# A change to a kernel

A Trainium2 kernel in raw Bass. Each change is traced through the code before it is run; then its result is given, and at the end why.

## The kernel

This version passes the check below. Parts that the changes do not touch are left out, as marked.

~~~python
from contextlib import ExitStack
import numpy as np
import concourse.bass as bass
from concourse import mybir
F32 = mybir.dt.float32
I32 = mybir.dt.int32
U32 = mybir.dt.uint32
BF16 = mybir.dt.bfloat16
F32R = mybir.dt.float32r
ALU = mybir.AluOpType
ACT = mybir.ActivationFunctionType
AX = mybir.AxisListType.X
P = 128
NB = 16
NT = 32
PHASES = (0, 7)
NEG = -1e30
TW = 11036
# ... lines 19 to 23 left out
L0F = [("gk", 16), ("gb", 16), ("w1", 1024), ("w3", 1024), ("w2", 2048), ("sw1", 128),
       ("sw3", 128), ("sw2", 128)]
L1F = [("phi", 2048), ("phib", 2048), ("phic", 16), ("ew", 8192)]
# ... lines 27 to 33 left out
L2F = [("wg", 16), ("w1", 2048), ("b1", 16), ("w3", 2048), ("b3", 16), ("w2", 2048), ("b2", 128)]
L3F = [("wg", 8), ("w1", 2048), ("w3", 2048), ("w2", 2048)]
PACKS = {"const": CONST, "mods": MODS, "l0a": L0A, "l0f": L0F, "l1f": L1F, "eb": EB, "sm": SM,
         "l2f": L2F, "l3f": L3F}
def width(spec):
    return sum(w for _, w in spec)
class Chain:
    def __init__(self, sem):
        self.sem, self.n = sem, 0
    def then(self, inst):
        inst.then_inc(self.sem, 1)
        self.n += 1
        return self.n
    def hold(self, e):
        if self.n:
            e.wait_ge(self.sem, self.n)
class Sig:
    def __init__(self, sem, base):
        self.sem, self.base = sem, base
    def __call__(self, v):
        return self.sem, self.base + v
def past(e, sig, v):
    if v > 0:
        e.wait_ge(sig.sem, sig.base + v)
def done(inst, sig, when=True):
    if when:
        inst.then_inc(sig.sem, 1)
class Region:
    def __init__(self, ap, width_):
        self.ap, self.w, self.at = ap, width_, 0
    def get(self, n):
        a = self.at
        self.at += n
        assert self.at <= self.w, (self.at, self.w)
        return self.ap[:, a:a + n]
    def many(self, n, w):
        return [self.get(w) for _ in range(n)]
def views(tile, spec, at=0):
    out = {}
    for n, w in spec:
        out[n] = tile[:, at:at + w]
        at += w
    return out
class K:
    pass
def sems(k, kind, **totals):
    out = {}
    for n, total in totals.items():
        key = f"{kind}_{n}"
        if key not in k.counted:
            k.counted[key] = [k.ctx.enter_context(k.nc.semaphore(key)), 0]
        sem, base = k.counted[key]
        out[n] = Sig(sem, base)
        k.counted[key][1] = base + total
    return out
def setup(nc, ctx, dram, out):
    k = K()
    k.nc, k.ctx, k.dram, k.out = nc, ctx, dram, out
    k.counted = {}
    sem = lambda n: ctx.enter_context(nc.semaphore(n))
    one = lambda n: Sig(sem(n), 0)
    k.cd, k.cp, k.ca, k.cq = (Chain(sem(f"s_{n}")) for n in ("dve", "pe", "act", "pool"))
    k.dsem = {n: sem(f"d_{n}") for n in list(PACKS) + ["x", "out"]}
# ... lines 97 to 102 stand in the diff
    k.W1 = sb("W1", width(L1F))
    k.W2 = sb("W2", width(L2F))
    k.W3 = sb("W3", width(SM))
    k.C_tile = sb("C", width(CONST))
    k.C = views(k.C_tile, CONST)
    k.modT = sb("modT", 4 * 96)
    k.gbbc = sb("gbbc", 2048)
# ... lines 110 to 114 left out
    k.s_aggr, k.s_h, k.s_turned, k.s_xn = one("s_aggr"), one("s_h"), one("s_turned"), one("s_xn")
    k.s_var, k.s_std = one("s_var"), one("s_std")
    k.s_row, k.s_rows = (one(f"s_gate_{n}") for n in ("row", "rows"))
    k.s_mexp, k.s_msT, k.s_mmm, k.s_mod = (one(f"s_mod_{n}") for n in ("exp", "sT", "mm", "mod"))
    k.n_stats = 0
    k.bank = [ctx.enter_context(nc.psum_tensor(f"ps{i}", [P, 512], F32)) for i in range(8)]
    return k
def load(k, e, name, tile):
    w = width(PACKS[name])
    e.dma_start(tile[:, 0:w], k.dram[name][:, :]).then_inc(k.dsem[name], 16)
def transpose(k, e, out, in_):
    return e.transpose(out, in_, k.C["ident"])
def stats(k, e, i):
    n = k.n_stats
    k.n_stats += 1
    st = k.st6[:, 6 * (n % 4):6 * (n % 4) + 6]
    past(e, k.s_aggr, n - 3)
    k.cd.then(e.bn_stats(st, k.X[:, i * 128:(i + 1) * 128]))
    k.cd.hold(e)
    e.bn_aggr(k.MV[:, 2 * i:2 * i + 2], st).then_inc(k.s_aggr.sem, 1)
# ... lines 135 to 138 left out
    r.at = width(MODS)
# ... lines 140 to 142 left out
    e.wait_ge(k.dsem["const"], 16)
    e.wait_ge(k.dsem["mods"], 16)
# ... lines 145 to 147 left out
    e.wait_ge(k.dsem["const"], 16)
# ... lines 149 to 155 left out
    e.wait_ge(k.dsem["const"], 16)
# ... lines 157 to 175 left out
    c.then(e.scalar_tensor_tensor(out=b, in0=g, scalar=-1.0, in1=g, op0=ALU.mult, op1=ALU.max))
# ... lines 177 to 182 left out
    g.l, g.no = l, no
# ... lines 184 to 192 left out
def gate_rows_act(k, g, e):
    for h in range(4):
        e.wait_ge(*k.s_row(4 * g.no + h + 1))
        e.activation(k.gbbc[:, 512 * h:512 * h + 512], k.bank[7 - h % 2][:, :], ACT.Copy).then_inc(k.s_rows.sem, 1)
def layernorm_plan(k, l, sub, no, region):
    n = K()
    n.no, n.s_c = no, 96 * l + 48 * sub
# ... lines 200 to 202 left out
    n0 = region.at
    n.xn = region.many(8, 128)
    region.at = n0
# ... lines 206 to 219 left out
def layernorm_pe(k, n, e, logits=None):
# ... lines 221 to 232 left out
    e.activation(n.v1, n.v1, ACT.Sqrt, bias=0.0, scale=1.0).then_inc(k.s_std.sem, 1)
# ... lines 234 to 241 left out
    a.l, a.w, a.t_w, a.no = l, w, t_w, no
    a.nG, a.HG, a.d, a.CH = 8, 8, 64, 4
    a.scale = a.d ** -0.5
# ... lines 245 to 259 left out
    a.Sb, a.Tb, a.Ob, a.side, a.acc = b_[0:3], b_[3:5], b_[5], b_[6], b_[7]
# ... lines 261 to 273 left out
        at = lambda lag: i - lag if 0 <= i - lag < a.units else None
# ... lines 275 to 341 left out
        g0 = 64 * (i // 2 % 2)
# ... lines 343 to 352 left out
    for i, at, odd, ahead, n in attention_rounds(a):
# ... lines 354 to 377 left out
    s, w, c_ = a.s, a.w, k.cd
# ... lines 379 to 385 left out
        rows = slice(64 * r, 64 * r + 64)
# ... lines 387 to 405 left out
                            a.side[:, 256:512].rearrange("p (t w) -> p t w", t=2), bv, ALU.add).then_inc(s["free"].sem, 1)
# ... lines 407 to 458 left out
    for i, at, odd, ahead, n in attention_rounds(a):
# ... lines 460 to 527 left out
    for i, at, odd, ahead, n in attention_rounds(a):
# ... lines 529 to 554 left out
        for at, c in ((0, 4), (512, 0)):
# ... lines 556 to 561 left out
    a.l, a.no, a.causal, a.w, a.t_w = l, no, causal, w, t_w
    a.scale = 8 ** -0.5
    a.slots = 4 * NB
    a.w1 = 128 if causal else 256
# ... lines 566 to 572 left out
    a.wo, a.msel, a.rows = R.get(128), R.get(4), [R.many(2, 32) for _ in range(2)]
# ... lines 574 to 736 left out
def heads_dve(k, a, e):
    s, w, c_ = a.s, a.w, k.cd
# ... lines 739 to 757 left out
    for step, n in heads_steps(a):
# ... lines 759 to 809 left out
        elif step in ("nat0", "nat1"):
# ... lines 811 to 814 left out
            o, free = heads_filled(a, e, step, n)
# ... lines 816 to 820 left out
        elif step == "wo":
            o, free = heads_filled(a, e, step, n)
            e.tensor_copy(a.wo, o[:, 0:128]).then_inc(free.sem, 1)
        elif step == "x":
            x = k.X[:, n * 256:n * 256 + 256]
            o, free = heads_filled(a, e, step, n)
# ... lines 827 to 831 left out
def heads_act(k, a, e):
# ... lines 833 to 836 left out
    for step, n in heads_steps(a):
        if step == "far":
            if n >= 2:
                e.wait_ge(*filled("pv", n - 2))
            for g in range(4):
                e.wait_ge(*s["far"](4 * n + g + 1))
                e.activation(a.PT[n % 2][:, 512 * g:512 * g + 256 + a.w1], a.far[g][:, 0:256 + a.w1], ACT.Exp, bias=0.0,
                             scale=a.scale).then_inc(s["exp"].sem, 1)
        elif step == "lat":
            if n >= 2:
                e.wait_ge(*filled("v", n - 2))
            o, free = heads_filled(a, e, step, n)
            e.activation(a.lats[n % 2][0:96, :], o[0:96, 0:256], ACT.Copy, bias=0.0, scale=1.0).then_inc(free.sem, 1)
        elif step in PARTS:
# ... lines 851 to 855 left out
            if a.causal:
                past(e, s["low"], m - 1)
                o, free = heads_filled(a, e, step, n)
# ... lines 859 to 864 left out
        elif step == "mt":
            past(e, s["far"], 16 * (n - 1))
            o, free = heads_filled(a, e, step, n)
            e.activation(a.mT[n % 2], o[:, 0:256], ACT.Copy, bias=0.0, scale=1.0).then_inc(free.sem, 1)
        elif step == "out":
# ... lines 870 to 873 left out
            o, free = heads_filled(a, e, step, n)
            e.activation(a.yT[n % 2], o[:, 0:256], ACT.Identity, bias=a.bga[:, n:n + 1],
                         scale=k.modT[:, 96 * a.l + 32 + n:96 * a.l + 33 + n]).then_inc(free.sem, 1)
        elif step == "back":
            if n >= 2:
                e.wait_ge(*filled("out", n - 2))
            o, free = heads_filled(a, e, step, n)
            e.activation(a.oc[n % 2], o[:, 0:256], ACT.Copy, bias=0.0, scale=1.0).then_inc(free.sem, 1)
def heads_pool(k, a, e):
    s = a.s
    e.wait_ge(*k.s_h(16 * a.no + 16))
    e.wait_ge(*a.t_w)
# ... lines 886 to 903 left out
                            channel_multiplier=-1).then_inc(s["kept"].sem, 1)
def v3(ap, n):
# ... lines 906 to 912 stand in the diff
            c.then(q.tensor_tensor(C4[:, :, e, 0:e], vals[:, :, 0:e], vals[:, :, e:e + 1].broadcast_to([P, NT, e]),
# ... lines 914 to 919 stand in the diff
    n = 8 if f.l == 3 else 16
    wg = f.w["gk"] if f.l == 0 else f.w["wg"]
    def batch(b):
        if b == 0:
            e.wait_ge(*f.ends[1])
        e.wait_ge(*k.s_h(16 * f.no + b + 1))
        for i in (2 * b, 2 * b + 1):
            done(e.matmul(k.bank[4][:, n * i:n * i + n], k.HT[:, 128 * i:128 * i + 128], wg, start=True, stop=True),
# ... lines 928 to 942 stand in the diff
    q.wait_ge(*f.s["gexp"](1))
    c.then(q.tensor_scalar(s, s, 1.0, None, ALU.add))
# ... lines 945 to 969 left out
    if l == 2:
        c.then(q.tensor_scalar(gr, gr, -1.0, None, ALU.add))
# ... lines 972 to 978 stand in the diff
    c.then(q.tensor_tensor(wt, m, rk, ALU.mult))
    c.hold(q)
# ... lines 981 to 984 left out
        c.hold(q)
    c.then(q.reciprocal(den, den))
# ... lines 987 to 1013 stand in the diff
    s, w, l, E = f.s, f.w, f.l, f.E
    for sem, v in f.ends:
# ... lines 1016 to 1035 stand in the diff
            e.matmul(k.bank[2 * (u % 2) + 1][:, :], w3, x, start=True, stop=True).then_inc(s["lifted"].sem, 1)
        if u >= 1:
# ... lines 1038 to 1064 stand in the diff
    gate_rows_act(k, f.gate, e)
    for sem, v in f.ends:
        e.wait_ge(sem, v)
    e.wait_ge(*s["comb"](1))
    for u in range(8 * E):
        x_e = u % E
# ... lines 1071 to 1087 stand in the diff
            x_e = u % E
            u_ = k.bank[2 * (u % 2) + 1]
# ... lines 1090 to 1142 stand in the diff
                    stats(k, e, 4 * B + 2 * hb)
                    stats(k, e, 4 * B + 2 * hb + 1)
def moe_pool(k, f, e):
# ... lines 1146 to 1152 stand in the diff
            o = f.ym[B % 2][:, 256 * hb:256 * hb + 256]
            e.wait_ge(*s["sum"](v + 1))
            past(e, s["tox"], B - 1)
            e.tensor_tensor(o.rearrange("p (t d) -> p t d", t=2),
                            f.acc[B % 2][:, 256 * hb:256 * hb + 256].rearrange("p (t d) -> p t d", t=2), g,
                            ALU.mult).then_inc(s["scaled"].sem, 1)
            x = k.X[:, 256 * b:256 * b + 256]
            e.wait_ge(*s["scaled"](3 * B + (3 if hb else 1)))
            e.tensor_tensor(x, x, o, ALU.add).then_inc(s["tox" if hb else "scaled"].sem, 1)
def pick_plan(k, l, no, gate, t_w, r):
    f = K()
    f.l, f.no, f.gate, f.t_w = l, no, gate, t_w
    f.w = views(k.W1, L3F)
    f.hrow, f.flat = k.hrow, k.out.rearrange("b t d -> (b t) d")
    f.S, f.Y, f.A, f.E0 = r.many(4, 256)
    f.sg, f.kk, f.t, f.cd, f.pr, f.thr, f.mx, f.need, f.c8, f.top = r.many(10, 8)
    f.two, f.run, f.dst, f.pre = r.many(4, 512)
# ... lines 1170 to 1176 left out
    f.sums, f.idx, f.wt = r.get(160), r.get(32), r.get(32)
    f.sil = r.many(3, 512)
    free = Region(k.W1[:, width(L3F):width(L1F)], width(L1F) - width(L3F))
    f.is_lo = [free.get(512).bitcast(BF16) for _ in range(8)]
    f.xT = free.many(2, 512)
    low = Region(k.W2, width(L2F))
    f.hx = low.get(4096)
    f.ys = low.many(2, 512)
    third = Region(k.W3, width(SM))
    f.h, f.xg = third.many(4, 512), third.many(3, 1024)
# ... lines 1187 to 1194 stand in the diff
def pick_rows(k, f, e):
# ... lines 1196 to 1205 stand in the diff
        i = 4 * g + j
        done(transpose(k, e, k.bank[g % 4][:, 128 * j:128 * j + 128], k.HT[:, 128 * i:128 * i + 128]), f.s["turned"], j == 3)
def pick_pe(k, f, e):
    s, w, banks = f.s, f.w, (k.bank[5], k.bank[6])
    for sem, v in f.ends:
        e.wait_ge(sem, v)
    e.wait_ge(*k.s_rows(4 * f.gate.no + 4))
    e.matmul(k.bank[7][:, 0:128], k.C["ones"], k.C["tri"], start=True, stop=True)
    e.matmul(k.bank[7][:, 128:256], k.C["tri"], k.C["ones"], start=True, stop=True).then_inc(s["numbers"].sem, 1)
# ... lines 1215 to 1219 left out
    e.matmul(banks[1][:, 0:8], k.C["ones"][0:8, :], f.top[0:8, :], start=True, stop=True).then_inc(s["answered"].sem, 1)
    pick_back(k, f, e, 2)
    pick_back(k, f, e, 3)
    for n in range(COUNTS):
        e.wait_ge(*s["asked"](n + 3))
        e.matmul(banks[n % 2][:, 0:8], k.C["ones"], f.c8, start=True, stop=True).then_inc(s["answered"].sem, 1)
# ... lines 1226 to 1229 left out
    e.matmul(banks[1][:, :], k.C["ones"], f.two, start=True, stop=True).then_inc(s["answered"].sem, 1)
# ... lines 1231 to 1233 left out
    for i in range(NT):
        one = f.is_lo[i % 8].rearrange("p (n e) -> p n e", e=8)
        e.wait_ge(*s["one"](i + 1))
        for x in range(8):
            done(e.matmul(k.bank[7][:, 20 * x:20 * x + 20], one[:, :, x], planes[:, :, i, :, x],
                          start=(i == 0 and x == 0), stop=(i == NT - 1 and x == 7)), s["found"], x == 7)
        if i == 8:
            e.wait_ge(*s["asked"](COUNTS + 4))
# ... lines 1242 to 1248 stand in the diff
                 s["turned"], j == 3)
        e.wait_ge(*s["taken"](x + 9))
        for u in (2 * x, 2 * x + 1):
            past(e, s["silu"], u - 1)
            e.matmul(k.bank[2 * (u % 2)][:, :], w["w1"][:, 128 * u:128 * u + 128], f.xT[x % 2], start=True,
                     stop=True).then_inc(s["gated"].sem, 1)
            past(e, s["hidden"], u - 1)
            e.matmul(k.bank[2 * (u % 2) + 1][:, :], w["w3"][:, 128 * u:128 * u + 128], f.xT[x % 2], start=True,
                     stop=True).then_inc(s["lifted"].sem, 1)
        e.wait_ge(*s["hidden"](2 * x + 2))
# ... lines 1259 to 1265 left out
def pick_act(k, f, e):
    s = f.s
    gate_rows_act(k, f.gate, e)
    for sem, v in f.ends:
        e.wait_ge(sem, v)
    def back(g):
        e.wait_ge(*s["turned"](g + 1))
        e.activation(f.hx[:, 512 * g:512 * g + 512], k.bank[g % 4][:, :], ACT.Copy, bias=0.0,
                     scale=1.0).then_inc(s["taken"].sem, 1)
# ... lines 1275 to 1279 left out
    e.activation(f.own, k.bank[7][:, 128:129], ACT.Copy, bias=0.0, scale=1.0).then_inc(s["numbered"].sem, 1)
# ... lines 1281 to 1283 left out
    e.activation(f.E0, f.E0, ACT.Exp, bias=0.0, scale=1.0).then_inc(s["gexp"].sem, 1)
    for g in range(2, 8):
        back(g)
    for x in range(8):
# ... lines 1288 to 1290 left out
        for u in (2 * x, 2 * x + 1):
            e.wait_ge(*s["gated"](u + 1))
            past(e, s["hidden"], u - 2)
            e.activation(f.sil[u % 3], k.bank[2 * (u % 2)][:, :], ACT.Silu, bias=0.0,
                         scale=1.0).then_inc(s["silu"].sem, 1)
def pick_dve(k, f, q):
    c_, s, banks = k.cd, f.s, (k.bank[5], k.bank[6])
    S, Y, A, E0 = f.S, f.Y, f.A, f.E0
    sg, kk, t, cd, pr, thr, mx, need, c8 = f.sg, f.kk, f.t, f.cd, f.pr, f.thr, f.mx, f.need, f.c8
    e_t = lambda ap: ap.rearrange("p (t e) -> p e t", e=8)
    over = lambda ap: ap.unsqueeze(1).broadcast_to([P, NT, 8])
    for sem, v in f.ends:
# ... lines 1303 to 1346 left out
    half = lambda ap: ap.rearrange("p (x c) -> p x c", x=2)
# ... lines 1348 to 1350 left out
    z, src, dst = 1, f.run, f.dst
    while z < NT:
# ... lines 1353 to 1356 left out
        src, dst = dst, src
# ... lines 1358 to 1363 left out
    B = f.slot
# ... lines 1365 to 1373 left out
    c_.then(q.scalar_tensor_tensor(out=Y, in0=Y, scalar=1.0, in1=B, op0=ALU.add, op1=ALU.mult))
# ... lines 1375 to 1385 left out
    at = lambda ap: ap.rearrange("p (t h e) -> p t h e", h=4, e=8)
# ... lines 1387 to 1422 left out
    for x in range(8):
        for u in (2 * x, 2 * x + 1):
            q.wait_ge(*s["silu"](u + 1))
            q.wait_ge(*s["lifted"](u + 1))
            past(q, s["down"], x - 1)
            q.tensor_tensor(f.h[u % 4], k.bank[2 * (u % 2) + 1][:, :], f.sil[u % 3], ALU.mult).then_inc(s["hidden"].sem, 1)
        q.wait_ge(*s["down"](x + 1))
        if x >= 2:
            q.wait_ge(f.d_add, 64 * (x - 1))
# ... lines 1432 to 1437 left out
def pick_pool(k, f, e):
    s, cp = f.s, k.cq
    r, back = f.rest, f.back
    e.wait_ge(*s["gexp"](1))
    src = f.E0
    for v in range(3):
        cp.then(e.tensor_copy(f.parts[v], src))
        cp.hold(e)
        if v < 2:
            cp.then(e.tensor_copy(back, f.parts[v]))
            cp.hold(e)
            cp.then(e.tensor_tensor(r, src, back, ALU.subtract))
            cp.hold(e)
            src = r
    e.nop().then_inc(s["split"].sem, 1)
    idx = f.idx.bitcast(U32)
    def fetch(n):
# ... lines 1455 to 1463 stand in the diff
    for x in range(8):
        e.wait_ge(*s["ys"](x + 1))
        if x:
            e.wait_ge(f.d_add, 64 * x)
        for j in range(4):
            e.indirect_dma_start(f.flat[:, :], bass.IndirectOffsetOnAxis(ap=idx[:, 4 * x + j:4 * x + j + 1], axis=0),
                                 f.ys[x % 2][:, 128 * j:128 * j + 128], None, compute_op=ALU.add).then_inc(f.d_add, 16)
# ... lines 1471 to 1474 left out
def soft_plan(k, no, *t_w):
    f = K()
    f.no, f.w, f.t_w = no, views(k.W1, L1F), t_w
# ... lines 1478 to 1484 left out
    f.E = r.many(2, 2048) + [f.yt, k.W2[:, 4096:6144]]
    f.bias, f.eighths = k.QK[0:16, 0:2048], k.QK[0:16, 2048:2176]
    r.at = n1
# ... lines 1488 to 1491 left out
    r.at = n1
    f.ET = [r.get(8192), f.w["ew"]]
    rw.at = 0
    f.dl, f.mT = rw.many(2, 512), rw.get(512)
    f.mb, f.yo, f.all = rw.many(2, 512), rw.many(2, 512), rw.many(2, 512)
    f.s1 = sems(k, "soft", turned=8, htok_a=4, htok_d=4, bias_a=1, bias_d=1, logits=4 * NT, taken=4 * NT, max=NT, slot=NT,
                shift=NT, exps=NT, inv=NT, soft=NT, gather=NT)
    f.s2 = sems(k, "soft", xt=1, turned=4, stats=1, std=1, norm=1, tanh=1, back=4, copied=4, y=4, yt=4)
    f.s3 = sems(k, "soft", turned=8, mT=8, sel=8, mb=8, logits=128, shift=128, exps=128, added=8, total=8, inv=16, soft=128,
                comb=128, gate=8, x=8)
# ... lines 1502 to 1505 left out
    for sem, v in f.t_w:
        e.wait_ge(sem, v)
def soft_pe(k, f, e):
    s, w, bank = f.s1, f.w, k.bank
# ... lines 1510 to 1527 left out
                         stop=True).then_inc(s["logits"].sem, 1)
# ... lines 1529 to 1551 left out
    turn = bank[7]
# ... lines 1553 to 1565 left out
        B, t = divmod(n, 16)
# ... lines 1567 to 1569 left out
                     stop=True).then_inc(s["logits"].sem, 1)
# ... lines 1571 to 1582 left out
                     start=(c == 0), stop=(c == 15)).then_inc(s["comb"].sem, 1)
# ... lines 1584 to 1594 left out
    s, w, bank, c_ = f.s1, f.w, k.bank, k.cd
    turn = bank[7]
# ... lines 1597 to 1636 left out
    e.tensor_scalar(f.sd, mv2[:, :, 1], 1e-5, None, ALU.add).then_inc(s["stats"].sem, 1)
# ... lines 1638 to 1654 left out
        B, t = divmod(n, 16)
# ... lines 1656 to 1679 left out
    s, w, bank = f.s1, f.w, k.bank
# ... lines 1681 to 1714 left out
        B, t = divmod(n, 16)
# ... lines 1716 to 1749 left out
        B, t = divmod(n, 16)
        E = f.ET[B % 2]
# ... lines 1752 to 1766 left out
    f.no, f.w, f.t_w = no, w, t_w
    r, r1, rw = Region(k.T, TW), Region(k.W1, width(L1F)), Region(k.W2, width(L2F))
    f.s = sems(k, "r1", **dict.fromkeys(("zero", "proj", "ra", "rd", "decay", "lev", "prod", "merge", "off",
        "ym", "yo", "st", "dx", "xm", "one", "rk", "var", "std"), 0))
# ... lines 1771 to 1785 left out
    for sem, v in f.t_w:
# ... lines 1787 to 1804 left out
    for B in range(9):
# ... lines 1806 to 1823 left out
        for j, (rows, c0, c1, a, b) in enumerate(parts):
# ... lines 1825 to 1920 left out
    for B in range(8):
# ... lines 1922 to 1934 left out
    bank = lambda i: k.bank[4 + (13 * B + i) % 3]
# ... lines 1936 to 1954 left out
    e.activation(d, d, ACT.Exp, scale=-1.0).then_inc(s["decay"].sem, 1)
# ... lines 1956 to 1993 left out
    for B in range(8):
# ... lines 1995 to 2005 left out
    w, s, c_ = f.w, f.s, k.cd
    x, dx = k.HT[:, 512 * B:512 * B + 512], f.dxa[B % 2]
    bank = lambda i: k.bank[4 + (13 * B + i) % 3]
# ... lines 2009 to 2030 left out
    s, c_ = f.s, k.cd
# ... lines 2032 to 2089 left out
    s, w, c_ = f.s2, f.w, k.cd
# ... lines 2091 to 2102 left out
    for B in range(10):
# ... lines 2104 to 2148 left out
def program(nc, dram, out, phases):
    ctx = ExitStack()
    with ctx:
        k = setup(nc, ctx, dram, out)
        d = {n: (s, 16) for n, s in k.dsem.items()}
        sm = views(k.W3, SM)
        mod = modulation_plan(k)
        r = lambda: Region(k.T, TW)
        ln = [None] * 8
        ln[0] = layernorm_plan(k, 0, 0, 0, r())
        a0 = attention_plan(k, 0, 0, views(k.W1, L0A), d["l0a"])
# ... lines 2160 to 2166 stand in the diff
        f1 = soft_plan(k, 3, d["l1f"], d["l0f"])
        ln[4] = layernorm_plan(k, 2, 0, 4, r())
        f2 = rwkv_plan(k, 4, sm, d["sm"], d["l1f"], d["l0f"])
        r1 = r()
        g2 = gate_rows_plan(k, 2, 1)
        ln[5] = layernorm_plan(k, 2, 1, 5, r1)
# ... lines 2173 to 2175 left out
        r1 = r()
        g3 = gate_rows_plan(k, 3, 2)
        ln[7] = layernorm_plan(k, 3, 1, 7, r1)
        f4 = pick_plan(k, 3, 7, g3, d["l3f"], r1)
# ... lines 2180 to 2182 left out
        def _(e):
            load(k, e, "const", k.C_tile)
            load(k, e, "mods", k.T)
            e.dma_start(k.X[:, :], dram["x"][:, :]).then_inc(k.dsem["x"], 16)
            load(k, e, "l0a", k.W1)
            load(k, e, "l0f", k.W2)
            e.wait_ge(*done_by(1))
# ... lines 2190 to 2195 stand in the diff
            e.wait_ge(*d["l0f"])
            load(k, e, "l2f", k.W2)
            e.wait_ge(*d["l1f"])
            load(k, e, "l3f", k.W1)
            e.wait_ge(*done_by(7))
            e.dma_start(out.rearrange("b (t p) d -> p (b t) d", p=128),
                        k.X[:, :].rearrange("p (i d) -> p i d", d=128)).then_inc(k.dsem["out"], 16)
            e.wait_ge(*d["l2f"])
# ... lines 2204 to 2210 stand in the diff
            modulation_pe(k, mod, e)
            layernorm_pe(k, ln[0], e)
# ... lines 2213 to 2219 stand in the diff
            soft_pe(k, f1, e)
            layernorm_pe(k, ln[4], e)
# ... lines 2222 to 2224 left out
            moe_pe(k, f3, e)
# ... lines 2226 to 2231 left out
        def _(e):
            modulation_dve(k, mod, e)
            e.wait_ge(*d["x"])
            for i in range(NT):
                stats(k, e, i)
# ... lines 2237 to 2243 stand in the diff
            soft_dve(k, f1, e)
            layernorm_dve(k, ln[4], e)
            rwkv_dve(k, f2, e)
            layernorm_dve(k, ln[5], e)
            moe_dve(k, f3, e)
# ... lines 2249 to 2251 left out
            pick_dve(k, f4, e)
        @block.scalar
        def _(e):
            modulation_act(k, mod, e)
# ... lines 2256 to 2262 stand in the diff
            soft_act(k, f1, e)
            layernorm_act(k, ln[4], e)
            rwkv_act(k, f2, e)
            layernorm_act(k, ln[5], e)
            moe_act(k, f3, e)
            layernorm_act(k, ln[6], e)
            heads_act(k, a3, e)
            layernorm_act(k, ln[7], e)
            pick_act(k, f4, e)
# ... lines 2272 to 2278 stand in the diff
            moe_pool(k, f3, e)
            heads_pool(k, a3, e)
            pick_pool(k, f4, e)
# ... lines 2282 to 2305 left out
    at = 0
# ... lines 2307 to 2327 left out
def _layouts(i):
    A = {n: np.asarray(v) for n, v in i.items()}
# ... lines 2330 to 2346 left out
    w2 = np.zeros((128, 8, 2, 128), np.float32)
# ... lines 2348 to 2380 left out
    w2 = A["L3_ffn_W2"].reshape(8, 128, 2, 128)
# ... lines 2382 to 2401 left out
~~~

## The check

Each version is built for the chip and then run in the instruction-level simulator with its race detector on. The run must end, and the outputs must be finite and agree with the reference within bounds. A version can fail by a data race, a semaphore race, a deadlock, NaN or inf, wrong values, a read of memory that it has not written, or a refusal by the build. The simulator fills memory that was never written with NaN and refuses most reads of bytes that still belong to an earlier tile. The race detector takes semaphore waits and drains, with what follows from them, as order. Queue order serves between TensorE's matmuls and transposes, except in the row-tile case below; on another engine it does not order a compute instruction's write after an earlier compute instruction's read, whatever the distance. It also counts as data races, when nothing orders them, two engines on one PSUM bank and 32-partition quadrant, reads included; two matmuls from different row tiles of one tiling mode into one bank and quadrant; and two Pool instructions in which different Q7 cores both read or both write the same 16 partitions, the cores being counted from each operand's start partition. A wait on an engine's compute instruction covers its earlier compute instructions. Most reads of SBUF or PSUM bytes last written under another tensor's name are refused, padding included.

## Change 1, to the kernel above

~~~diff
--- before.py
+++ after.py
@@ -97,6 +97,7 @@
     k.d_row, k.d_add = sem("d_row"), sem("d_add")
     k.d_in = [sem(f"d_in{i}") for i in range(3)]
     k.hrow = nc.dram_tensor("hrow_dram", (NB * 256, 256), F32, kind="Internal").ap()
+    k.crow = nc.dram_tensor("crow_dram", (16, NB * 256), F32, kind="Internal").ap()
     sb = lambda n, w: ctx.enter_context(nc.sbuf_tensor(n, [P, w], F32))
     k.X = sb("X", 4096)
     k.HT = sb("HT", 4096)
@@ -906,7 +907,7 @@
     return ap.rearrange("p (t e) -> p t e", e=n)
 def bc(ap, n):
     return ap.unsqueeze(len(ap.shape)).broadcast_to(list(ap.shape) + [n])
-def rank(c, q, vals, n, C, out):
+def rank(c, q, vals, n, C, out, between=None):
     C4 = C.rearrange("p (t e j) -> p t e j", e=n, j=n)
     for e in range(n):
         if e:
@@ -914,6 +915,8 @@
                                    ALU.is_ge))
         c.then(q.tensor_tensor(C4[:, :, e, e:n], vals[:, :, e:n], vals[:, :, e:e + 1].broadcast_to([P, NT, n - e]),
                                ALU.is_gt))
+        if between is not None and e % 3 == 2:
+            between()
     c.hold(q)
     c.then(q.tensor_reduce(out, C4, AX, ALU.add))
 def logits_pe(k, f, e):
@@ -928,15 +931,13 @@
                  f.s["logits"], i == NT - 1)
     return batch
 def gate_groups_plan(k, f, r, spare):
-    nc_ = 17 if f.l == 0 else 16
-    f.comb = v3(r.get(NT * nc_), nc_)
-    n0 = r.at
-    f.g = spare.get(512), spare.get(512), r.get(128), r.get(128), r.get(512), r.get(512), r.get(32), r.get(8192)
-    r.at = n0
+    f.comb = v3(r.get(NT * 16), 16)
+    f.g = (spare.get(512), spare.get(512), r.get(128), r.get(128), r.get(512), r.get(512), r.get(32),
+           r.get(4096).bitcast(BF16))
 def gate_groups_act(k, f, e):
     e.wait_ge(*f.s["logits"](1))
     e.activation(f.g[0], k.bank[4][:, 0:512], ACT.Exp, bias=0.0, scale=-1.0).then_inc(f.s["gexp"].sem, 1)
-def gate_groups_dve(k, f, q):
+def gate_groups_dve(k, f, q, between=None):
     c, l, w = k.cd, f.l, f.w
     s, m, g, gr, rk, wt, den, C = f.g
     s3, m3, g3, gr3, w3_, rk3 = v3(s, 16), v3(m, 16), v3(g, 4), v3(gr, 4), v3(wt, 16), v3(rk, 16)
@@ -972,7 +973,9 @@
         c.hold(q)
         c.then(q.tensor_tensor(m4, m4, bc(gr, 4), ALU.add))
         c.hold(q)
-    rank(c, q, m3, 16, C, rk3)
+    if between is not None:
+        between()
+    rank(c, q, m3, 16, C, rk3, between)
     c.hold(q)
     c.then(q.tensor_scalar(rk, rk, 4.0, None, ALU.is_lt))
     c.hold(q)
@@ -987,27 +990,151 @@
     c.hold(q)
     c.then(q.tensor_scalar(den, den, 2.5, None, ALU.mult))
     c.hold(q)
-    if l == 0:
-        c.then(q.memset(f.comb[:, :, 16:17], 1.0))
     q.tensor_tensor(f.comb[:, :, 0:16], w3_, bc(den, 16), ALU.mult).then_inc(f.s["comb"].sem, 1)
+FOLD_LAG = 5
+def fold_plan(k, l, no, gate, t_w, r):
+    f = K()
+    f.l, f.no, f.gate, f.t_w = l, no, gate, t_w
+    f.w = views(k.W2, L0F)
+    spare = k.W2[:, width(L0F):width(L2F)]
+    n0 = r.at
+    gate_groups_plan(k, f, r, Region(spare, spare.shape[1]))
+    free = Region(r.ap[:, n0 + 512:r.at], r.at - n0 - 512)
+    f.cB, f.t, f.cT = free.many(3, 512), free.many(2, 512), free.many(2, 512)
+    f.h, f.sg = r.many(FOLD_LAG + 2, 512), r.many(2, 512)
+    f.acc, f.turn = (k.bank[4], k.bank[5]), (k.bank[6], k.bank[7])
+    f.w2 = f.w["w2"].rearrange("p (x r d) -> p x r d", x=8, r=2)
+    f.crow = k.crow
+    f.s = sems(k, "f", logits=1, gexp=1, comb=1, gated=72, lifted=72, silu=72, hidden=72, down=72, sum=8, scaled=64, ct=8,
+               ctp=8, folded=1)
+    f.d_co, f.d_cb = k.d_row, k.d_in
+    f.ends = (k.s_h(16 * no + 16), t_w)
+    return f
+def fold_rows(k, f, e):
+    def put(g):
+        e.wait_ge(*f.s["ct"](g + 1))
+        e.dma_start(f.crow[:, 512 * g:512 * g + 512], f.cT[g % 2][0:16, :]).then_inc(f.d_co, 16)
+    put(0)
+    put(1)
+    for B in range(8):
+        e.wait_ge(f.d_co, 16 * (B + 1))
+        for x in range(8):
+            u = 8 * B + x
+            past(e, f.s["scaled"], u - 2)
+            for r in range(2):
+                e.dma_start(f.cB[u % 3][64 * r:64 * r + 64, :],
+                            f.crow[2 * x + r:2 * x + r + 1, 512 * B:512 * B + 512].broadcast_to([64, 512])).then_inc(
+                                f.d_cb[u % 3], 16)
+            if x == 5 and 1 <= B < 7:
+                put(B + 1)
+def fold_turns(u):
+    if u == FOLD_LAG:
+        return (0, 1)
+    B, x = divmod(u - FOLD_LAG, 9)
+    return (B + 1,) if x == 2 and 1 <= B < 7 else ()
+def fold_pe(k, f, e):
+    s, w = f.s, f.w
+    e.wait_ge(*f.t_w)
+    e.wait_ge(*k.s_h(16 * f.no + 16))
+    for u in range(72 + FOLD_LAG):
+        if u < 72:
+            B, x_e = divmod(u, 9)
+            x = k.HT[:, 512 * B:512 * B + 512]
+            w1 = w["sw1"] if x_e == 8 else w["w1"][:, 128 * x_e:128 * x_e + 128]
+            w3 = w["sw3"] if x_e == 8 else w["w3"][:, 128 * x_e:128 * x_e + 128]
+            past(e, s["silu"], u - 1)
+            e.matmul(k.bank[2 * (u % 2)][:, :], w1, x, start=True, stop=True).then_inc(s["gated"].sem, 1)
+            past(e, s["hidden"], u - 1)
+            e.matmul(k.bank[2 * (u % 2) + 1][:, :], w3, x, start=True, stop=True).then_inc(s["lifted"].sem, 1)
+        for g in fold_turns(u):
+            if g == 0:
+                e.wait_ge(*s["comb"](1))
+                e.wait_ge(*k.s_rows(4 * f.gate.no + 4))
+            past(e, s["ct"], g - 1)
+            for j in range(4):
+                done(transpose(k, e, f.turn[g % 2][0:16, 128 * j:128 * j + 128], f.comb[:, 4 * g + j, :]), s["ctp"], j == 3)
+        d = u - FOLD_LAG
+        if d >= 0:
+            B, x_e = divmod(d, 9)
+            hh = f.h[d % len(f.h)]
+            if x_e == 0:
+                past(e, s["sum"], B - 1)
+            if d == 0:
+                e.wait_ge(*s["folded"](1))
+            e.wait_ge(*(s["scaled"](8 * B + x_e + 1) if x_e < 8 else s["hidden"](d + 1)))
+            w2 = f.w2[:, x_e, 0] if x_e < 8 else w["sw2"]
+            for j in range(4):
+                done(e.matmul(f.acc[B % 2][:, 128 * j:128 * j + 128], hh[:, 128 * j:128 * j + 128], w2,
+                              start=(x_e == 0 and j == 0), stop=(x_e == 8 and j == 3)), s["down"], j == 3)
+def fold_act(k, f, e):
+    s = f.s
+    gate_groups_act(k, f, e)
+    gate_rows_act(k, f.gate, e)
+    for u in range(72):
+        e.wait_ge(*s["gated"](u + 1))
+        past(e, s["hidden"], u - 1)
+        e.activation(f.sg[u % 2], k.bank[2 * (u % 2)][:, :], ACT.Silu, bias=0.0, scale=1.0).then_inc(s["silu"].sem, 1)
+        for g in fold_turns(u):
+            e.wait_ge(*s["ctp"](g + 1))
+            if g > 1:
+                e.wait_ge(f.d_co, 16 * (g - 1))
+            e.activation(f.cT[g % 2][0:16, :], f.turn[g % 2][0:16, :], ACT.Copy, bias=0.0,
+                         scale=1.0).then_inc(s["ct"].sem, 1)
+def fold_dve(k, f, e):
+    s, c_ = f.s, k.cd
+    def hidden(u):
+        e.wait_ge(*s["silu"](u + 1))
+        e.wait_ge(*s["lifted"](u + 1))
+        past(e, s["down"], u + 1 - len(f.h))
+        e.tensor_tensor(f.h[u % len(f.h)], k.bank[2 * (u % 2) + 1][:, :], f.sg[u % 2], ALU.mult).then_inc(s["hidden"].sem, 1)
+    def scale(u):
+        B, x_e = divmod(u, 9)
+        if x_e == 8:
+            return
+        n = 8 * B + x_e
+        hh = f.h[u % len(f.h)]
+        e.wait_ge(f.d_cb[n % 3], 32 * (n // 3 + 1))
+        e.wait_ge(*s["hidden"](u + 1))
+        e.tensor_tensor(hh, hh, f.cB[n % 3], ALU.mult).then_inc(s["scaled"].sem, 1)
+    def end(B):
+        rows = lambda ap: ap.rearrange("p (b t d) -> p b t d", b=2, t=2)
+        g = k.gbbc[:, 256 * B:256 * B + 256].rearrange("p (b d) -> p b d", b=2).unsqueeze(2).broadcast_to([P, 2, 2, 128])
+        x, t = k.X[:, 512 * B:512 * B + 512], f.t[B % 2]
+        e.wait_ge(*s["down"](9 * B + 9))
+        e.wait_ge(*k.s_rows(4 * f.gate.no + 4))
+        e.tensor_tensor(rows(t), rows(f.acc[B % 2][:, :]), g, ALU.mult).then_inc(s["sum"].sem, 1)
+        e.wait_ge(*s["sum"](B + 1))
+        c_.then(e.tensor_tensor(x, x, t, ALU.add))
+        c_.hold(e)
+        for j in range(4):
+            stats(k, e, 4 * B + j)
+    early = iter(range(FOLD_LAG + 1))
+    gate_groups_dve(k, f, e, lambda: hidden(next(early)))
+    scale(0)
+    for u in range(FOLD_LAG + 1, 72 + FOLD_LAG + 2):
+        if u - FOLD_LAG < 72:
+            scale(u - FOLD_LAG)
+        if u < 72:
+            hidden(u)
+        B, x_e = divmod(u - FOLD_LAG - 1, 9)
+        if x_e == 0 and B:
+            end(B - 1)
+def fold_pool(k, f, e):
+    e.wait_ge(*f.t_w)
+    e.tensor_tensor(f.w2[:, :, 0], f.w2[:, :, 0], f.w2[:, :, 1], ALU.add).then_inc(f.s["folded"].sem, 1)
 def moe_plan(k, l, no, gate, t_w, r):
     f = K()
     f.l, f.no, f.gate, f.t_w = l, no, gate, t_w
-    f.w = views(k.W2, {0: L0F, 2: L2F}[l])
-    spare = k.W2[:, width(L0F):width(L2F)] if l == 0 else k.W1[:, width(L3F):width(L1F)]
+    f.w = views(k.W2, L2F)
+    spare = k.W1[:, width(L3F):width(L1F)]
     gate_groups_plan(k, f, r, Region(spare, spare.shape[1]))
+    r.at = 512
     f.sg, f.h, f.acc, f.ym = r.many(3, 512), r.many(3, 512), r.many(2, 512), r.many(2, 512)
-    if l == 0:
-        f.yb, f.E = [(k.bank[4], k.bank[5]), (k.bank[6], k.bank[7])], 9
-    else:
-        f.yb, f.E = [(k.bank[4],), (k.bank[5],), (k.bank[6],)], 16
-    f.cT = r.get(4096) if l == 2 else None
+    f.yb, f.E = k.bank[4:7], 16
+    f.cT = r.get(4096)
     u = 8 * f.E
-    totals = dict(logits=1, gexp=1, comb=1, gated=u, lifted=u, silu=u, hidden=u, half={0: 64, 2: 8}[l], down=u,
-                  sum=u + (8 if l == 2 else 0), scaled=24, tox=8)
-    if l == 2:
-        totals |= dict(ct=8, ctp=8)
-    f.s = sems(k, "f", **totals)
+    f.s = sems(k, "f", logits=1, gexp=1, comb=1, gated=u, lifted=u, silu=u, hidden=u, half=8, down=u, sum=u + 8, scaled=24,
+               tox=8, ct=8, ctp=8)
     f.ends = (k.s_h(16 * no + 16), t_w)
     return f
 def moe_pe(k, f, e):
@@ -1016,20 +1143,15 @@
         e.wait_ge(sem, v)
     e.wait_ge(*s["comb"](1))
     e.wait_ge(*k.s_rows(4 * f.gate.no + 4))
-    if l == 2:
-        for g in range(8):
-            past(e, s["ct"], g - 1)
-            for j in range(4):
-                done(transpose(k, e, k.bank[4 + g % 2][0:16, 128 * j:128 * j + 128], f.comb[:, 4 * g + j, :]), s["ctp"],
-                     j == 3)
+    for g in range(8):
+        past(e, s["ct"], g - 1)
+        for j in range(4):
+            done(transpose(k, e, k.bank[4 + g % 2][0:16, 128 * j:128 * j + 128], f.comb[:, 4 * g + j, :]), s["ctp"], j == 3)
     for u in range(8 * E + 1):
         if u < 8 * E:
             B, x_e = divmod(u, E)
             x = k.HT[:, 512 * B:512 * B + 512]
-            if l == 0 and x_e == 8:
-                w1, w3 = w["sw1"], w["sw3"]
-            else:
-                w1, w3 = w["w1"][:, 128 * x_e:128 * x_e + 128], w["w3"][:, 128 * x_e:128 * x_e + 128]
+            w1, w3 = w["w1"][:, 128 * x_e:128 * x_e + 128], w["w3"][:, 128 * x_e:128 * x_e + 128]
             past(e, s["silu"], u - 1)
             e.matmul(k.bank[2 * (u % 2)][:, :], w1, x, start=True, stop=True).then_inc(s["gated"].sem, 1)
             past(e, s["hidden"], u - 1)
@@ -1038,27 +1160,19 @@
             d = u - 1
             B, x_e = divmod(d, E)
             hh = f.h[d % 3]
-            v = d + (B + 1 if l == 2 else 0)
-            if l == 2 and x_e == 0:
+            v = d + B + 1
+            if x_e == 0:
                 past(e, s["sum"], v - 3)
                 e.wait_ge(*s["ct"](8))
                 for j in range(4):
                     i = 4 * B + j
-                    done(e.matmul(f.yb[(v - 1) % 3][0][:, 128 * j:128 * j + 128], f.cT[0:16, 128 * i:128 * i + 128],
+                    done(e.matmul(f.yb[(v - 1) % 3][:, 128 * j:128 * j + 128], f.cT[0:16, 128 * i:128 * i + 128],
                                   w["b2"][0:16, :], start=True, stop=True), s["half"], j == 3)
-            ys = f.yb[v % len(f.yb)]
-            two = l == 0 and x_e < 8
-            past(e, s["sum"], v - len(f.yb) + 1)
+            past(e, s["sum"], v - 2)
             e.wait_ge(*s["hidden"](d + 1))
             for j in range(4):
-                if two:
-                    o, rhs = ys[j // 2][:, 256 * (j % 2):256 * (j % 2) + 256], w["w2"][:, 256 * x_e:256 * x_e + 256]
-                else:
-                    o = ys[0][:, 128 * j:128 * j + 128]
-                    rhs = w["sw2"] if l == 0 else w["w2"][:, 128 * x_e:128 * x_e + 128]
-                m = e.matmul(o, hh[:, 128 * j:128 * j + 128], rhs, start=True, stop=True)
-                done(m, s["down"], j == 3)
-                done(m, s["half"], two and j == 1)
+                done(e.matmul(f.yb[v % 3][:, 128 * j:128 * j + 128], hh[:, 128 * j:128 * j + 128],
+                              w["w2"][:, 128 * x_e:128 * x_e + 128], start=True, stop=True), s["down"], j == 3)
 def moe_act(k, f, e):
     s, w, l, E = f.s, f.w, f.l, f.E
     gate_groups_act(k, f, e)
@@ -1071,17 +1185,16 @@
         e.wait_ge(*s["gated"](u + 1))
         past(e, s["hidden"], u - 2)
         e.activation(f.sg[u % 3], k.bank[2 * (u % 2)][:, :], ACT.Silu,
-                     bias=(w["b1"][:, x_e:x_e + 1] if l == 2 else 0.0), scale=1.0).then_inc(s["silu"].sem, 1)
+                     bias=w["b1"][:, x_e:x_e + 1], scale=1.0).then_inc(s["silu"].sem, 1)
 def moe_dve(k, f, e):
     s, w, l, E, c_ = f.s, f.w, f.l, f.E, k.cd
     for sem, v in f.ends:
         e.wait_ge(sem, v)
     gate_groups_dve(k, f, e)
     e.wait_ge(*s["comb"](1))
-    if l == 2:
-        for g in range(8):
-            e.wait_ge(*s["ctp"](g + 1))
-            e.tensor_copy(f.cT[0:16, 512 * g:512 * g + 512], k.bank[4 + g % 2][0:16, :]).then_inc(s["ct"].sem, 1)
+    for g in range(8):
+        e.wait_ge(*s["ctp"](g + 1))
+        e.tensor_copy(f.cT[0:16, 512 * g:512 * g + 512], k.bank[4 + g % 2][0:16, :]).then_inc(s["ct"].sem, 1)
     at = [None] * 4
     for u in range(8 * E + 1):
         if u < 8 * E:
@@ -1090,53 +1203,29 @@
             e.wait_ge(*s["silu"](u + 1))
             e.wait_ge(*s["lifted"](u + 1))
             past(e, s["down"], u - 2)
-            if l == 2:
-                e.scalar_tensor_tensor(out=f.h[u % 3], in0=u_[:, :], scalar=w["b3"][:, x_e:x_e + 1], in1=f.sg[u % 3],
-                                       op0=ALU.add, op1=ALU.mult).then_inc(s["hidden"].sem, 1)
-            else:
-                e.tensor_tensor(f.h[u % 3], u_[:, :], f.sg[u % 3], ALU.mult).then_inc(s["hidden"].sem, 1)
+            e.scalar_tensor_tensor(out=f.h[u % 3], in0=u_[:, :], scalar=w["b3"][:, x_e:x_e + 1], in1=f.sg[u % 3],
+                                   op0=ALU.add, op1=ALU.mult).then_inc(s["hidden"].sem, 1)
         if u >= 1:
             d = u - 1
             B, x_e = divmod(d, E)
             A = f.acc[B % 2]
-            v = d + (B + 1 if l == 2 else 0)
-            if l == 2 and x_e == 0:
+            v = d + B + 1
+            if x_e == 0:
                 e.wait_ge(*s["half"](B + 1))
                 past(e, s["tox"], B - 1)
-                e.tensor_copy(A, f.yb[(v - 1) % 3][0][:, :]).then_inc(s["sum"].sem, 1)
+                e.tensor_copy(A, f.yb[(v - 1) % 3][:, :]).then_inc(s["sum"].sem, 1)
                 at = [s["sum"](v)] * 4
-            ys = f.yb[v % len(f.yb)]
-            two = l == 0 and x_e < 8
-            for q in range(2 if two else 1):
-                for j in range(4):
-                    i = 4 * B + j
-                    if l == 0:
-                        c = f.comb[:, i, 2 * x_e + q:2 * x_e + q + 1] if x_e < 8 else f.comb[:, i, 16:17]
-                    else:
-                        c = f.comb[:, i, x_e:x_e + 1]
-                    a = A[:, 128 * j:128 * j + 128]
-                    if two:
-                        src = ys[j // 2][:, 256 * (j % 2) + 128 * q:256 * (j % 2) + 128 * q + 128]
-                        if q == 0 and j == 0:
-                            e.wait_ge(*s["half"](8 * B + x_e + 1))
-                        if q == 0 and j == 2:
-                            e.wait_ge(*s["down"](d + 1))
-                    else:
-                        src = ys[0][:, 128 * j:128 * j + 128]
-                        if j == 0:
-                            e.wait_ge(*s["down"](d + 1))
-                    end = j == 3 and q == (1 if two else 0)
-                    if x_e == 0 and q == 0 and l != 2:
-                        past(e, s["tox"], B - 1)
-                        m = e.tensor_scalar(a, src, c, None, ALU.mult)
-                    else:
-                        e.wait_ge(*at[j])
-                        m = e.scalar_tensor_tensor(out=a, in0=src, scalar=c, in1=a, op0=ALU.mult, op1=ALU.add)
-                    if end:
-                        m.then_inc(s["sum"].sem, 1)
-                        at[j] = s["sum"](v + 1)
-                    else:
-                        at[j] = (c_.sem, c_.then(m))
+            e.wait_ge(*s["down"](d + 1))
+            for j in range(4):
+                a, src = A[:, 128 * j:128 * j + 128], f.yb[v % 3][:, 128 * j:128 * j + 128]
+                e.wait_ge(*at[j])
+                m = e.scalar_tensor_tensor(out=a, in0=src, scalar=f.comb[:, 4 * B + j, x_e:x_e + 1], in1=a, op0=ALU.mult,
+                                           op1=ALU.add)
+                if j == 3:
+                    m.then_inc(s["sum"].sem, 1)
+                    at[j] = s["sum"](v + 1)
+                else:
+                    at[j] = (c_.sem, c_.then(m))
             if x_e == E - 1:
                 for hb in range(2):
                     e.wait_ge(*s["tox"](B + 1)) if hb else e.wait_ge(*s["scaled"](3 * B + 2))
@@ -1146,7 +1235,7 @@
     s, E, l = f.s, f.E, f.l
     e.wait_ge(*k.s_rows(4 * f.gate.no + 4))
     for B in range(8):
-        v = B * E + E - 1 + (B + 1 if l == 2 else 0)
+        v = B * E + E + B
         for hb in range(2):
             b = 2 * B + hb
             g = k.gbbc[:, 128 * b:128 * b + 128].unsqueeze(1).broadcast_to([P, 2, 128])
@@ -1187,8 +1276,8 @@
     f.s = sems(k, "f", logits=1, gexp=1, gated=16, lifted=16, silu=16, hidden=16, down=8)
     f.s |= sems(k, "p", asked=COUNTS + 4, answered=COUNTS + 4, shifted=1, numbers=1, numbered=1, turned=16, taken=16, split=1,
                 spread=1, one=NT, found=NT, place=1, ys=8)
-    f.d_row, f.d_add = k.d_row, k.d_add
-    f.d_in = k.d_in
+    f.d_row, f.d_add = Sig(k.d_row, 16 * 8), k.d_add
+    f.d_in = [Sig(k.d_in[i], 32 * len(range(i, 64, 3))) for i in range(3)]
     f.ends = (k.s_h(16 * no + 16), t_w)
     return f
 COUNTS = 32
@@ -1196,10 +1285,10 @@
     e.wait_ge(*k.s_rows(4 * f.gate.no + 4))
     for j in range(2):
         e.dma_start(f.hrow.rearrange("(b t p) d -> p b t d", t=2, p=128)[:, :, j, 128:256],
-                    k.gbbc[:, :].rearrange("p (b d) -> p b d", d=128)).then_inc(f.d_row, 16)
+                    k.gbbc[:, :].rearrange("p (b d) -> p b d", d=128)).then_inc(f.d_row.sem, 16)
     e.wait_ge(*f.s["taken"](8))
     e.dma_start(f.hrow.rearrange("(i p) d -> p i d", p=128)[:, :, 0:128],
-                f.hx.rearrange("p (i d) -> p i d", d=128)).then_inc(f.d_row, 16)
+                f.hx.rearrange("p (i d) -> p i d", d=128)).then_inc(f.d_row.sem, 16)
 def pick_back(k, f, e, g):
     past(e, f.s["taken"], g - 3)
     for j in range(4):
@@ -1242,7 +1331,7 @@
             e.matmul(k.bank[6][:, 0:8], k.C["ones"], f.c8, start=True, stop=True).then_inc(s["answered"].sem, 1)
     e.wait_ge(*s["place"](1))
     for x in range(8):
-        e.wait_ge(f.d_in[x % 3], 64 * (x // 3 + 1))
+        e.wait_ge(*f.d_in[x % 3](64 * (x // 3 + 1)))
         past(e, s["taken"], x + 7)
         for j in range(4):
             done(transpose(k, e, k.bank[6 + x % 2][:, 128 * j:128 * j + 128], f.xg[x % 3][:, 256 * j:256 * j + 128]),
@@ -1455,9 +1544,9 @@
         past(e, s["ys"], n - 2)
         for j in range(4):
             e.indirect_dma_start(f.xg[n % 3][:, 256 * j:256 * j + 256], None, f.hrow[:, :],
-                                 bass.IndirectOffsetOnAxis(ap=idx[:, 4 * n + j:4 * n + j + 1], axis=0)).then_inc(f.d_in[n % 3], 16)
+                                 bass.IndirectOffsetOnAxis(ap=idx[:, 4 * n + j:4 * n + j + 1], axis=0)).then_inc(f.d_in[n % 3].sem, 16)
     e.wait_ge(*s["place"](1))
-    e.wait_ge(f.d_row, 48)
+    e.wait_ge(*f.d_row(48))
     for x in range(3):
         fetch(x)
     e.wait_ge(k.dsem["out"], 16)
@@ -2160,7 +2249,7 @@
         r1 = r()
         g0 = gate_rows_plan(k, 0, 0)
         ln[1] = layernorm_plan(k, 0, 1, 1, r1)
-        f0 = moe_plan(k, 0, 1, g0, d["l0f"], r1)
+        f0 = fold_plan(k, 0, 1, g0, d["l0f"], r1)
         ln[2] = layernorm_plan(k, 1, 0, 2, r())
         a1 = heads_plan(k, 1, 2, True, dict(sm, wo=sm["wproj"], bo=sm["bproj"]), d["sm"])
         ln[3] = layernorm_plan(k, 1, 1, 3, r())
@@ -2190,6 +2279,7 @@
             load(k, e, "sm", k.W3)
             e.wait_ge(*d["l0a"])
             load(k, e, "l1f", k.W1)
+            fold_rows(k, f0, e)
             e.wait_ge(*f1.s1["gather"](NT))
             load(k, e, "eb", f1.eb)
             e.wait_ge(*done_by(5))
@@ -2204,7 +2294,7 @@
             e.wait_ge(*d["l3f"])
             pick_rows(k, f4, e)
             e.wait_ge(*d["out"])
-            e.wait_ge(k.d_row, 48)
+            e.wait_ge(*f4.d_row(48))
             e.wait_ge(k.d_add, 512)
         @block.tensor
         def _(e):
@@ -2213,7 +2303,7 @@
             attention_pe(k, a0, e)
             layernorm_pe(k, ln[1], e, logits_pe(k, f0, e))
             gate_rows_pe(k, g0, e)
-            moe_pe(k, f0, e)
+            fold_pe(k, f0, e)
             layernorm_pe(k, ln[2], e)
             heads_pe(k, a1, e)
             layernorm_pe(k, ln[3], e)
@@ -2237,7 +2327,7 @@
             layernorm_dve(k, ln[0], e, k.s_mod(1))
             attention_dve(k, a0, e)
             layernorm_dve(k, ln[1], e)
-            moe_dve(k, f0, e)
+            fold_dve(k, f0, e)
             layernorm_dve(k, ln[2], e)
             heads_dve(k, a1, e)
             layernorm_dve(k, ln[3], e)
@@ -2256,7 +2346,7 @@
             layernorm_act(k, ln[0], e)
             attention_act(k, a0, e)
             layernorm_act(k, ln[1], e)
-            moe_act(k, f0, e)
+            fold_act(k, f0, e)
             layernorm_act(k, ln[2], e)
             heads_act(k, a1, e)
             layernorm_act(k, ln[3], e)
@@ -2272,7 +2362,7 @@
         @block.gpsimd
         def _(e):
             attention_pool(k, a0, e)
-            moe_pool(k, f0, e)
+            fold_pool(k, f0, e)
             heads_pool(k, a1, e)
             soft_pool(k, f1, e)
             rwkv_pool(k, f2, e)
~~~

### Trace

**Step 1. The hunks in order.**
- `setup`: adds the DRAM tensor `crow` (16 x 4096 fp32).
- `rank`: adds the callback `between`, called at e % 3 == 2.
- `gate_groups_plan`: comb is always 16 wide, and C becomes 4096 fp32 words seen as 8192 bf16.
- `gate_groups_dve`: takes `between` and drops the memset of column 16.
- New `fold_*` functions: banks 0-3 for gate and lift, 4/5 for acc, 6/7 for turn. Buffers are h[7], sg[2], cB[3], t[2] and cT[2]. Semaphores are the "f" family plus d_row and d_in[0..2].
- `moe_*`: specialised to layer 2.
- `pick_*`: d_row gets base 128 and d_in gets bases 32*22, 32*21 and 32*21.
- `program`: calls fold_* for layer 0, with `fold_rows` on the sync queue.

**Step 2. Space.** Comb takes 0:512. The g temporaries take 128+128+512+512+32+4096 = 5408 words, so r.at is 5920. h adds 3584 and sg adds 1024, which gives 10528 against TW = 11036. `free` covers 512:5920 and hands out 7*512 = 3584. Both fit.

**Step 3. Does cB, t or cT overwrite live gate temporaries?** cB lies on g, gr, rk, wt, den and the start of C; t and cT lie on C. ACT writes cT after `ctp`, and PE transposes only after `e.wait_ge(*s["comb"](1))`. comb is the last gate instruction on DVE, and a wait on it covers the earlier ones. cB follows ct. DVE writes t after the `c.hold(q)` that follows the reduce. The overlap is ordered.

**Step 4. bf16 C.** The view has 32*16*16 = 8192 elements, matching `p (t e j)`. It holds 0 and 1, and `tensor_reduce` writes fp32 `rk3`, so the counts are exact and the accumulator output is not narrow.

**Step 5. Removed waits in `fold_dve` and `fold_act`.** The waits on `f.ends` are gone. ACT waits `logits(1)`, which PE raises after `s_h(16*no+b+1)` up to b = 15 and after `f.ends[1]` at b = 0. DVE waits `gexp(1)`, which ACT raises after that. The order is carried through.

**Step 6. Number of callbacks.** There is one call before `rank`, then one each at e = 2, 5, 8, 11 and 14, which makes six. `early` yields 0..5, so `hidden(0..5)` all run and the iterator is not overrun. PE issues units 0..5 before it waits for comb at u = 5, since the matmuls come before `for g in fold_turns(u)`. ACT likewise does silu 5 before waiting for ctp. No cycle here.

**Step 7. Slots.**
- h: unit 7 takes slot 0 and waits down(1); unit 71 waits down(65), which is unit 64.
- sg[u%2]: ACT waits hidden(u-1).
- Bank 2*(u%2) waits silu(u-1), and the odd bank waits hidden(u-1).
- acc: B = 2 reuses bank 4 after sum(1).
- turn: g = 2 waits ct(1). The gate rows in banks 7/6 are evacuated before `s_rows(4*no+4)`.

All of these hold.

**Step 8. Accumulation.** `start=(x_e == 0 and j == 0)` clears the whole bank's bits once. Columns for j = 1..3 then overwrite, and x_e = 1..8 add. Only one group set is open per bank. The Trainium skill's PSUM page describes this form as working with disjoint columns.

**Step 9. Weights.** Pool sums w2[:, :, 0] and w2[:, :, 1] after t_w, and PE waits `folded(1)` at d = 0. cB rows 64r:64r+64 carry comb column 2x+r. Equality with the old result needs each half of w2 to be zero on the other expert's rows. `w2 = np.zeros((128, 8, 2, 128)...` suggests that, but the fill lines are left out.

**Step 10. Deadlock in the middle.** Sync issues the unit 13 rows and then put(2), which waits ct(3). PE makes ctp(3) at u = 16 after hidden(15), silu(15) and, at d = 10, scaled(10), which is n = 9. Its rows were issued before put(2). put(7) is issued at B = 6, x = 5, before the 128 wait at B = 7. No cycle.

**Step 11. cB semaphores.** Each n has two DMAs on `d_cb[n%3]`, and DVE waits 32*(n//3+1). The next pair on that semaphore, n+3, is issued after `past(scaled, n+1)`, so n has been scaled and its total waited for. At n = 63 the wait is 32*22 = 704 on index 0, which matches the pick base. These are safe.

**Step 12. The crow semaphore, first trips.** Sync runs `put(0)` and then `put(1)`. Each waits only `ct(g+1)` and issues a DMA with `.then_inc(f.d_co, 16)`. Neither waits for the first transfer. Then at B = 0 it runs `e.wait_ge(f.d_co, 16 * (B + 1))`, that is >= 16, while 32 may be on its way.

Can put(1) supply the 16? Both are issued from the sync queue. The Trainium skill's DMA page says that completion is not FIFO per issuing engine, and that with two DMAs in flight on one semaphore a wait for the first one's total can pass on the second one's increments. `ct(2)` orders put(1)'s issue after ACT's copy, not after put(0)'s completion. No line between the two puts waits for d_co. The question therefore stays open and becomes a finding: the wait for 16 can be met by either increment.

The next lines read `f.crow[2*x+r..., 0:512]`, written by put(0). If the wait was met by put(1), columns 0:512 may not have been written, so the DRAM read is unordered too.

**Step 13. Later trips on d_co.** B = 1 waits 32, the full total. put(2) comes after that and B = 2 waits 48, so one put is outstanding at a time; the last wait is 128. ACT's wait of 16 for g = 2 comes at u = 16. PE reached it through scaled(10), whose rows came after d_co 32, so both puts are already ordered before it. Only the first wait is ambiguous.

**Step 14. d_row in pick.** pick adds three increments above 128 and waits for 128+48, the total. Sync has already waited for 128. This differs from step 12, where a partial count is waited for.

**Step 15. Layer 2 simplification.** v = d+B+1, and Pool's B*E+E+B equals B*E+E-1+B+1. The removed branches belonged to layer 0. The counts are unchanged.

**Step 16. Weighing.** The one fault is the wait of 16 on d_co with put(0) and put(1) both outstanding. Its structure is present on every run. The semaphore ambiguity is met before the unordered read of crow that it allows. What remains uncertain is whether the detector takes two transfers of one queue as finishing in order. The forecast is a report of a semaphore race at the first `wait_ge(f.d_co, 16)`.

Verdict before the run: it fails with a semaphore race (chance of passing: 24 in 100).

### Result

The version failed with a semaphore race.

~~~text
SemaphoreRace: SP (I-66) waits for semaphore $115 d_row >= 16, which can be met by SP (I-62) (incremented it to 16) and also by SP (I-64) (incremented it to 32): on hardware the wait may pass after either.
~~~

## Trying a fix

Step 12 found this. Message I-62 and I-64 are the transfers of `put(0)` and `put(1)`, which bring d_row to 16 and 32; I-66 is the B = 0 wait. A wait between the puts also orders their increments for ACT's later wait for 16.

~~~diff
--- before.py
+++ after.py
@@ -1016,4 +1016,5 @@
         e.dma_start(f.crow[:, 512 * g:512 * g + 512], f.cT[g % 2][0:16, :]).then_inc(f.d_co, 16)
     put(0)
+    e.wait_ge(f.d_co, 16)
     put(1)
     for B in range(8):
~~~

`put(1)` is now issued only after d_row has reached 16, so neither the B = 0 wait nor ACT's wait at g = 2 can be met by its increment first. Totals stay at 128, and `put(0)` depends on nothing later, so no cycle appears. Later puts were already one at a time. The main risk is a second fault that this early stop hid, such as values resting on the left-out fill of w2. Chance of passing: 79 in 100.

The patched version stopped with an error in the simulator.

~~~text
RuntimeError: Attempt to update semaphore #117 d_in0 in software dma but it must start at 0 and instead its value is 704
~~~

### A second try, on top of the first

The first fault is gone: the run gets beyond the d_row wait, and another fault shows. Semaphore #117, d_in0, must be at 0 when a software DMA first updates it. `fold_rows` puts 22 pairs on it from the sync queue, 44 * 16 = 704; then `fetch(0)` on Pool meets that value. The change's `f.d_cb = k.d_in` set this off; a base in `pick_plan` shifts only the waits. d_in1 and d_in2, at 672, have the same slip. d_add is incremented only by Pool, d_row only by sync. The repair here leaves d_in to Pool. The finished load semaphores mods, x and l0a are raised only by the sync queue, each stands at 16, and their earlier waits stay valid, so fold can count above 16 there without using more semaphores.

~~~diff
--- before.py
+++ after.py
@@ -1008,5 +1008,5 @@
     f.s = sems(k, "f", logits=1, gexp=1, comb=1, gated=72, lifted=72, silu=72, hidden=72, down=72, sum=8, scaled=64, ct=8,
                ctp=8, folded=1)
-    f.d_co, f.d_cb = k.d_row, k.d_in
+    f.d_co, f.d_cb = k.d_row, [Sig(k.dsem[n], 16) for n in ("mods", "x", "l0a")]
     f.ends = (k.s_h(16 * no + 16), t_w)
     return f
@@ -1026,5 +1026,5 @@
                 e.dma_start(f.cB[u % 3][64 * r:64 * r + 64, :],
                             f.crow[2 * x + r:2 * x + r + 1, 512 * B:512 * B + 512].broadcast_to([64, 512])).then_inc(
-                                f.d_cb[u % 3], 16)
+                                f.d_cb[u % 3].sem, 16)
             if x == 5 and 1 <= B < 7:
                 put(B + 1)
@@ -1095,5 +1095,5 @@
         n = 8 * B + x_e
         hh = f.h[u % len(f.h)]
-        e.wait_ge(f.d_cb[n % 3], 32 * (n // 3 + 1))
+        e.wait_ge(*f.d_cb[n % 3](32 * (n // 3 + 1)))
         e.wait_ge(*s["hidden"](u + 1))
         e.tensor_tensor(hh, hh, f.cB[n % 3], ALU.mult).then_inc(s["scaled"].sem, 1)
@@ -1279,5 +1279,5 @@
                 spread=1, one=NT, found=NT, place=1, ys=8)
     f.d_row, f.d_add = Sig(k.d_row, 16 * 8), k.d_add
-    f.d_in = [Sig(k.d_in[i], 32 * len(range(i, 64, 3))) for i in range(3)]
+    f.d_in = [Sig(k.d_in[i], 0) for i in range(3)]
     f.ends = (k.s_h(16 * no + 16), t_w)
     return f
~~~

Pool now finds all three d_in semaphores at 0, and pick waits from base 0. Fold's waits become 16 + 32 * (n // 3 + 1). Its row DMAs follow the completed loads through the gate chain, so the older waits for 16 cannot be met early by them. Risks are a left-out use of a load semaphore that expects exactly one load, and wrong values, which the check compares only after the run. Chance of passing: 84 in 100.

The patched version passed the check.

The run confirms both repairs in the simulator; the patched version was not run on a chip. The patch cures the faults: `put(1)` waits for the first transfer, and Pool again finds d_in at 0. It gives up the overlap of the first two puts, and pick's base on d_in. The ACT wait that the first try also named was already ordered, as step 13 says. Other semaphores need no mending in the printed lines.

## Why change 1 failed

The Trainium skill's DMA page decides the first fault: DMAs of one issuing engine need not complete in order, so two in flight on one semaphore can meet a wait meant for the first. Before the change `k.d_row` carried only pick's three DMAs, and their waits asked for the full total.

The second fault has its own rule, given by the simulator's message and matched by that page's advice to dedicate a DMA semaphore that is 0 at first DMA use. A software DMA's semaphore must not carry counts from elsewhere when Pool first updates it. A base kept in Python changes what a wait asks for, not what the semaphore holds. Before the change only Pool's fetches raised `k.d_in`.

A chip would be exposed to the first fault too: the wait may pass before `put(0)` has landed, and the next DMAs read `crow` columns 0:512. Actual wrong data on a chip: not run.

The trace in hindsight. The forecast was right for the first report, and steps 12 and 13 decided it. The run settled step 16's doubt: the checker does not take two transfers issued from one queue as finishing in order. But step 16's "The one fault" is false. Step 11 recounts 704 correctly and its ordering holds, yet "These are safe" misses that pick's software DMAs then meet a semaphore that is not at 0; the base it approves does not help. Step 9 rested on the left-out lines that fill `w2`; the patched version keeps the fold, so its pass supports that reading for the simulator's check.

To carry over. When a change issues several DMAs on one semaphore, look for each wait at the increments that it does not count. Each is safe when it is ordered after the wait, or after the increments that the wait counts; issue order on one queue gives neither. When it lends a semaphore to another phase, check also which kind of DMA raises it next, since a software DMA's semaphore must start at 0.
